# A change to a kernel

A Trainium2 kernel in raw Bass. Each change is traced through the code before it is run; then its result is given, and at the end why.

## The inputs

From the reference program:

~~~python
kernel_name = 'mk_adj_ffn_d1_adj_r2_10da6a'
_drawn_inputs = setup_inputs
def setup_inputs(seed: int=0):
    np.random.seed(seed)
    _w = jnp.asarray
    def _rec_inputs():
        import jax
        import jax.numpy as jnp
        _gk = jax.random.key(seed)
        x = -0.0002928 + 1 * jax.random.normal(jax.random.fold_in(_gk, 1), (128, 64, 128), jnp.float32)
        _a = jax.random.bernoulli(jax.random.fold_in(_gk, 2), 0.125, (64, 64))
        _a = jnp.logical_or(_a, jnp.swapaxes(_a, -1, -2))
        _a = jnp.logical_or(_a, jnp.eye(64, dtype=bool))
        adj = _a.astype(jnp.int32)
        return (x, adj)
    x, adj = _rec_inputs()
    def _L0_gnn_setup():
        import jax, jax.numpy as jnp
        import numpy as np
        ALPHA = 0.2
        key = jax.random.key(seed)
        k1, k2, k3, k4 = jax.random.split(key, 4)
        B, N, Din, Dout = (8, 1024, 128, 128)
        h = jax.random.normal(k1, (B, N, Din), dtype=jnp.float32)
        adj = jax.random.randint(k2, (N, N), 0, 2, dtype=jnp.int32)
        w_bound = float(np.sqrt(6.0 / (Din + Dout)))
        a_bound = float(np.sqrt(6.0 / (2 * Dout + 1)))
        W = jax.random.uniform(k3, (Din, Dout), dtype=jnp.float32, minval=-w_bound, maxval=w_bound)
        a = jax.random.uniform(k4, (2 * Dout, 1), dtype=jnp.float32, minval=-a_bound, maxval=a_bound)
        return {'h': h, 'adj': adj, 'W': W, 'a': a}
    _L0_gnn_all = _L0_gnn_setup()
    _L0_gnn_in = {k: v for k, v in _L0_gnn_all.items() if k in ('W', 'a')}
    del _L0_gnn_all
    def _L0_ffn_setup():
        import jax, jax.numpy as jnp
        import numpy as np
        B, S, D, H, E, K = (8, 4096, 128, 512, 8, 2)
        key = jax.random.key(seed)
        ks = jax.random.split(key, 7)
        s_in = 1.0 / np.sqrt(D)
        s_hid = 1.0 / np.sqrt(H)
        return {'x': jax.random.normal(ks[0], (B, S, D), dtype=jnp.float32), 'Wg': jax.random.uniform(ks[1], (E, D), jnp.float32, -s_in, s_in), 'bg': jax.random.uniform(ks[2], (E,), jnp.float32, -s_in, s_in), 'W1': jax.random.uniform(ks[3], (E, H, D), jnp.float32, -s_in, s_in), 'b1': jax.random.uniform(ks[4], (E, H), jnp.float32, -s_in, s_in), 'W2': jax.random.uniform(ks[5], (E, D, H), jnp.float32, -s_hid, s_hid), 'b2': jax.random.uniform(ks[6], (E, D), jnp.float32, -s_hid, s_hid)}
    _L0_ffn_all = _L0_ffn_setup()
    _L0_ffn_in = {k: v for k, v in _L0_ffn_all.items() if k in ('Wg', 'bg', 'W1', 'b1', 'W2', 'b2')}
    del _L0_ffn_all
    return {'x': x, 'adj': adj, 'L0_gnn_W': _L0_gnn_in['W'], 'L0_gnn_a': _L0_gnn_in['a'], 'L0_ffn_Wg': _L0_ffn_in['Wg'], 'L0_ffn_bg': _L0_ffn_in['bg'], 'L0_ffn_W1': _L0_ffn_in['W1'], 'L0_ffn_b1': _L0_ffn_in['b1'], 'L0_ffn_W2': _L0_ffn_in['W2'], 'L0_ffn_b2': _L0_ffn_in['b2']}
def setup_inputs(seed=0):
    import zlib
    import numpy as np
    out = dict(_drawn_inputs(seed))
    spreads = {}
    factors = {'L0_ffn_b1': 4.006, 'L0_ffn_b2': 3.186}
    for name, (base, spread) in spreads.items():
        noise = np.random.default_rng([zlib.crc32(name.encode()), seed]).standard_normal(out[name].shape)
        drawn = base * np.exp(spread * noise) if base else spread * noise
        out[name] = jnp.asarray(drawn.astype(out[name].dtype))
    for name, factor in factors.items():
        out[name] = (out[name] * factor).astype(out[name].dtype)
    return out
~~~

## The kernel

This version passes the check below. Parts that the changes do not touch are left out, as marked.

~~~python
import concourse.bass as bass
from concourse import mybir
from contextlib import ExitStack
F32 = mybir.dt.float32
F32R = mybir.dt.float32r
BF16 = mybir.dt.bfloat16
I32 = mybir.dt.int32
U32 = mybir.dt.uint32
ALU = mybir.AluOpType
ACT = mybir.ActivationFunctionType
AX = mybir.AxisListType.X
P = 128
NODES = 64
TOKENS = 128 * NODES
D = 128
H = 512
E = 8
SUB = 4
GROUP = SUB * P
GROUPS = TOKENS // GROUP
HC = H // P
WEIGHT, ID = D, D + 1
ROW = D + 2
# ... lines 24 to 26 left out
AHEAD = 4
BATCHES = [slice(0, 1), slice(1, AHEAD)]
BATCH = AHEAD - 1
# ... lines 30 to 44 stand in the diff
LOADS = 4
LEAD = 2
# ... lines 47 to 50 left out
C_EXPERT = C_BEFORE + P
# ... lines 52 to 70 stand in the diff
    with ctx:
        def sb(name, shape, dt=F32):
            return ctx.enter_context(nc.sbuf_tensor(name, shape, dt))
# ... lines 74 to 83 stand in the diff
        ident_b = sb("ident_b", [P, P], BF16)
# ... lines 85 to 102 left out
        w1_raw = sb("w1_raw", [P, E, H])
        w2_raw = sb("w2_raw", [P, E, HC, D])
        w1_hi = sb("w1_hi", [P, E, H], F32R)
        w1_lo = sb("w1_lo", [P, E, H], F32R)
        w2_hi = sb("w2_hi", [P, E, HC, D], F32R)
        w2_lo = sb("w2_lo", [P, E, HC, D], F32R)
        pad_rows = sb("pad_rows", [P, 2, SUB, ROW])
        x_all = sb("x_all", [P, GROUPS, SUB, D])
# ... lines 111 to 139 left out
        rows = [sb(f"rows{q}", [P, 2, SUB, ROW]) for q in range(2)]
# ... lines 141 to 144 left out
        gap = sb("gap", [P, SUB])
# ... lines 146 to 159 stand in the diff
        blocks_i = sb("blocks_i", [P, E], I32)
        blocks_r = sb("blocks_r", [P, E])
        blocks_m = sb("blocks_m", [P, E])
# ... lines 163 to 172 stand in the diff
        xl = sb("xl", [P, GROUP], F32R)
        meta = sb("meta", [P, META, SUB, 2])
        hr = [v[:, :, :].rearrange("p s d -> p (s d)") for v in (z, score, prob, prob_t)]
        hh = sb("hh", [P, HC, GROUP], F32R)
        hl = sb("hl", [P, HC, GROUP], F32R)
# ... lines 178 to 187 stand in the diff
        ps_gate_late = ps_setup[:, 128:128 + SUB * E]
        ps_x, ps_yt, ps_y = bank[0], bank[5], bank[6]
        ps_h = bank[1:5]
# ... lines 191 to 203 left out
        row_zeros = sem("row_zeros")
# ... lines 205 to 210 left out
        pads_ok = sem("pads_ok")
# ... lines 212 to 254 left out
        gap_ok = sem("gap_ok")
# ... lines 256 to 262 stand in the diff
        chosenb_ok = sem("chosenb_ok")
        rowid_ok = sem("rowid_ok")
        rowx_ok = sem("rowx_ok")
        rowp_ok = sem("rowp_ok")
        rank_ps = sem("rank_ps")
# ... lines 268 to 281 stand in the diff
        pairs_ok = sem("pairs_ok")
        pads_out = sem("pads_out")
        beyond_out = sem("beyond_out")
        xs_in = sem("xs_in")
        xs_ps = sem("xs_ps")
        xh_ok = sem("xh_ok")
        xl_ok = sem("xl_ok")
# ... lines 289 to 295 left out
        yb_ok = sem("yb_ok")
# ... lines 297 to 319 stand in the diff
            for t in range(end):
                at(t)
        def block_bound(eng, e):
            return eng.value_load(until_i[0:1, e:e + 1], min_val=SURE_BLOCKS + 1, max_val=MOST_BLOCKS)
# ... lines 324 to 334 stand in the diff
            eng.dma_start(xs[:, :, :], slots[bass.ds(first_row, GROUP), :].rearrange("(p s) r -> p s r", s=SUB)
                          ).then_inc(xs_in, 16)
        def sure_row(i):
            return i // 2 * CAP + i % 2 * GROUP
# ... lines 339 to 342 left out
        def _(sp):
            sp.dma_start(a_sb[:, :], a).then_inc(c_a, 16)
            sp.dma_start(cst[:, :], consts).then_inc(c_cst, 16)
            sp.dma_start(x_all[:, 0, :, :], x_groups[0]).then_inc(x_in[0], 16)
            sp.dma_start(wt_sb[:, :], wt).then_inc(c_wt, 16)
            sp.wait_ge(int_zeros, 1)
            sp.dma_start(adj_i[0:NODES, 0:NODES], adj).then_inc(c_adj0, 16)
            sp.dma_start(adj_i[NODES:P, NODES:P], adj).then_inc(c_adj1, 16)
            sp.dma_start(w_sb[:, :], w).then_inc(c_w, 16)
            sp.dma_start(x_all[:, 1, :, :], x_groups[1]).then_inc(x_in[1], 16)
            sp.dma_start(wg_sb[:, :], wg_t).then_inc(c_wg, 16)
            sp.dma_start(bg_sb[:, :], bg.partition_broadcast(P)).then_inc(c_bg, 16)
            for g in range(2, LOADS):
                sp.dma_start(x_all[:, g, :, :], x_groups[g]).then_inc(x_in[g], 16)
            with sp.Fori(1, GROUPS // LOADS) as m:
                for n in range(LOADS):
                    sp.wait_ge(x_in[n], 16 * m)
                    sp.dma_start(x_all[:, bass.ds(LOADS * m + n, 1), :, :],
                                 x_groups[bass.ds(LOADS * m + n, 1)].rearrange("g p s d -> p g s d")).then_inc(x_in[n], 16)
            sp.dma_start(w1_raw[:, :, :], w1_t).then_inc(c_w1, 16)
# ... lines 363 to 368 stand in the diff
                                         (SUB * g + SUB, 16 * 2 * SUB * m, 32 * g)]
                sp.wait_ge(xn2_ok, xn2_due)
                if later(m):
                    sp.wait_ge(rows_out[q], sent)
                if later(g):
# ... lines 374 to 379 stand in the diff
                for q in range(2):
# ... lines 381 to 386 left out
            sp.wait_ge(table_ok, 1)
            bounds = [SURE_BLOCKS]
# ... lines 389 to 391 left out
            for k in range(LEAD):
                sp.dma_start(slots[bass.ds(n + ((E - 1) * CAP + (k + 1) * GROUP), GROUP), :].rearrange("(p s) r -> p s r", s=SUB),
                             pad_rows[:, (E - 1) % 2, :, :]).then_inc(beyond_out, 16)
            for e in range(E - 1):
                bounds.append(block_bound(sp, e))
                sp.wait_ge(pads_out, 16 * max(e + 1, 2))
                with sp.Fori(bounds[e], bounds[e + 1]) as i:
                    row = nc.s_assert_within((i - bounds[e]) * GROUP + rest_row(e), rest_row(e), (e + 1) * CAP - GROUP,
                                             skip_runtime_bounds_check_because="an expert has at most TOKENS tokens")
                    load_block(sp, row, i)
            bounds.append(block_bound(sp, E - 1))
# ... lines 403 to 434 stand in the diff
                if gr is not None:
                    pool.wait_ge(slot_ok, gr + 1)
                    pool.wait_ge(rowx_ok, 32 * (gr + 1))
                    pool.sem_inc(stood, 1)
                    for k in range(2):
                        for j in range(SUB):
                            nc.gpsimd.indirect_dma_start(
                                out=slots, out_offset=bass.IndirectOffsetOnAxis(
# ... lines 443 to 483 stand in the diff
            act.wait_ge(c_cst, 16)
            nc.scalar.copy(act_scratch[:, :], cst[:, 0:1]).then_inc(yb_ok, FIRST)
            def high_halves(e):
# ... lines 487 to 490 left out
                nc.scalar.copy(w2_hi[:, bass.ds(e, 1), :, :].rearrange("p e c d -> p (e c d)"),
                               w2_raw[:, bass.ds(e, 1), :, :].rearrange("p e c d -> p (e c d)")).then_inc(hi_ok, 1)
# ... lines 493 to 535 left out
            def second_norm(gx, q):
# ... lines 537 to 539 left out
                for j in range(SUB):
                    nc.scalar.activation(xn2[q][:, j, :], x_all[:, bass.ds(gx, 1), j, :].rearrange("p g d -> p (g d)"), ACT.Identity, bias=shift[:, j:j + 1],
                                         scale=rstds[:, bass.ds(gx, 1), 0, j]).then_inc(xn2_ok, 1)
# ... lines 543 to 632 left out
            def pad(e):
                n = act.value_load(count_i[0:1, e:e + 1], min_val=0, max_val=TOKENS)
                act.dma_start(slots[bass.ds(n + e * CAP, GROUP), :].rearrange("(p s) r -> p s r", s=SUB),
                              pad_rows[:, e % 2, :, :]).then_inc(pads_out, 16)
            by_steps(act, step, GROUPS)
            drain()
            for i in range(2, SURE_BLOCKS):
# ... lines 640 to 645 left out
                if i == 3:
                    act.wait_ge(pads_ok, 2)
                    act.wait_ge(table_ok, 1)
# ... lines 649 to 651 left out
            bounds = [SURE_BLOCKS]
            for e in range(E):
# ... lines 654 to 656 left out
                with act.Fori(bounds[e], bounds[e + 1]) as i:
# ... lines 658 to 660 left out
                    if e == E - 1:
                        act.wait_ge(beyond_out, 16 * LEAD)
                        row = nc.s_assert_within((i - bounds[e]) * GROUP + (e * CAP + LEAD * GROUP), e * CAP + LEAD * GROUP,
                                                 (e + 1) * CAP + (LEAD - 1) * GROUP,
# ... lines 665 to 674 stand in the diff
            nc.vector.memset(sure[:, 0:SURE], 2.0)
# ... lines 676 to 681 stand in the diff
            nc.vector.memset(count_f[:, 0, :], 0.0).then_inc(start_ok, 1)
# ... lines 683 to 692 stand in the diff
            last.then_inc(a_rep_ok, 1)
# ... lines 694 to 698 left out
            def first_stats(b):
# ... lines 700 to 710 left out
                nc.vector.tensor_scalar(var1[:, BATCHES[b], :], mv1[:, BATCHES[b], :, 1], EPS, None, ALU.add).then_inc(var1_ok, 1)
            def first_rstd(b):
                n = BATCHES[b].stop - BATCHES[b].start
                dve.wait_ge(root1_ok, b + 1)
                nc.vector.tensor_tensor(square[:, 0:n, :], root[:, 0:n, :], root[:, 0:n, :], ALU.mult).then_inc(square1_ok, 1)
# ... lines 716 to 721 left out
            def add_counts(gr):
# ... lines 723 to 725 left out
                nc.vector.tensor_tensor(rank[:, :, :], ps_rank.rearrange("p (t e) -> p t e", t=SUB),
                                        base[:, :, :], ALU.add).then_inc(rank_ok, 1)
# ... lines 728 to 743 left out
            def write_slots(gr, q, m):
# ... lines 745 to 747 left out
                with nc.allow_low_precision(reason="one term of a sum is a slot's number, the others are zero"):
                    nc.vector.tensor_reduce(slot_i[q][:, :], slot_p[:, :, :, :].rearrange("p k t e -> p (k t) e"),
                                            AX, ALU.add).then_inc(slot_ok, 1)
# ... lines 751 to 755 left out
            def residual(gx):
                dve.wait_ge(u_ok, gx + 1)
                nc.vector.scalar_tensor_tensor(x_all[:, bass.ds(gx, 1), :, :].rearrange("p g s d -> p (g s) d"),
                                               u[:, :, :], -1.0,
                                               x_all[:, bass.ds(gx, 1), :, :].rearrange("p g s d -> p (g s) d"),
                                               ALU.add, ALU.add).then_inc(x2_ok, 1)
            def second_stats(gx):
                dve.wait_ge(x2_ok, gx + 1)
                dve.sem_inc(met, 1)
# ... lines 765 to 775 stand in the diff
                for j in range(SUB):
# ... lines 777 to 789 left out
            def choose(gl):
# ... lines 791 to 794 left out
                nc.vector.tensor_tensor(logit[:, :, :], gate.rearrange("p (t e) -> p t e", t=SUB),
                                        bg_sb[:, None, :].to_broadcast([P, SUB, E]), ALU.add).then_inc(logit_ok, 1)
                dve.wait_ge(logit_ok, gl + 1)
                dve.sem_inc(met, 1)
# ... lines 799 to 802 left out
                nc.vector.tensor_tensor(gap[:, :], top[:, :, 1], top[:, :, 0], ALU.subtract).then_inc(gap_ok, 1)
# ... lines 804 to 807 left out
                nc.vector.tensor_copy(top_f[:, :, :], top_i[:, :, 0:2].rearrange("p t k -> p k t")).then_inc(topf_ok, 1)
                dve.wait_ge(topf_ok, gl + 1)
# ... lines 810 to 818 stand in the diff
                    dve.wait_ge(rank_ps, gl)
                nc.vector.tensor_tensor(chosen_b[:, :, :], chosen[:, 0, :, :], chosen[:, 1, :, :], ALU.add
                                        ).then_inc(chosenb_ok, 1)
            def newton_1(gx):
                dve.wait_ge(root2_ok, gx + 1)
                n = norms(gx)
                nc.vector.tensor_tensor(square2[:, 0:n, :], root2[:, 0:n, :], root2[:, 0:n, :], ALU.mult).then_inc(square2_ok, 1)
# ... lines 826 to 830 left out
            def newton_3(gx):
# ... lines 832 to 835 left out
                nc.vector.scalar_tensor_tensor(rstds[:, bass.ds(gx, 1), 0:n, :].rearrange("p g k s -> p (g k) s"), square2[:, 0:n, :],
                                               1.5, root2[:, 0:n, :], ALU.add, ALU.mult).then_inc(rstd2_ok, 1)
# ... lines 838 to 842 left out
            def gap_sum(gl):
                dve.wait_ge(gape_ok, gl + 1)
                nc.vector.tensor_scalar(gap_1[:, :], gap_e[:, :], 1.0, None, ALU.add).then_inc(gap1_ok, 1)
            def first_weight(gl, q, m):
# ... lines 847 to 849 left out
                nc.vector.reciprocal(rows[1 - q][:, 0, :, WEIGHT], gap_1[:, :]).then_inc(p1_ok, 1)
            def second_weight(gl, q):
                dve.wait_ge(p1_ok, gl + 1)
# ... lines 853 to 864 stand in the diff
                    first_stats(0)
                if gr is not None:
# ... lines 867 to 869 left out
                if gx is not None and norms(gx) > 1:
                    of = gx + AHEAD
                    dve.wait_ge(x_in[of % LOADS], 16 * (of // LOADS + 1))
# ... lines 873 to 880 left out
                if g1 is not None:
                    dve.wait_ge(score_ok, g1 + 1)
                    nc.vector.tensor_reduce(neg_max[:, :], score[:, :, :], AX, ALU.max, negate=True).then_inc(neg_ok, 1)
# ... lines 884 to 886 left out
                if g0 is not None:
# ... lines 888 to 896 left out
                    if later(g0):
                        dve.wait_ge(xn1_ps, g0)
                    for j in range(SUB):
                        nc.vector.tensor_scalar(xn1[:, j, :], x_all[:, bass.ds(g0, 1), j, :].rearrange("p g d -> p (g d)"),
# ... lines 901 to 908 stand in the diff
                    choose(gl)
                if g1 is not None:
                    dve.wait_ge(exp_ok, SUB * g1 + SUB)
                    if later(g1):
# ... lines 913 to 945 left out
            def low_x(i):
                dve.wait_ge(xh_ok, i + 1)
                nc.vector.tensor_tensor(xl[:, :], ps_x[:, :], xh[:, :].bitcast(F32), ALU.subtract).then_inc(xl_ok, 1)
            def keep_meta(i):
# ... lines 950 to 961 stand in the diff
                                      ).then_inc(ys_ok, 1)
            def halve(i, c):
# ... lines 964 to 970 left out
                else:
# ... lines 972 to 983 stand in the diff
                                        ).then_inc(blocks_ok, 1)
                nc.vector.tensor_copy(count_i[:, :], count_f[:, GROUPS, :])
                dve.wait_ge(blocks_ok, 1)
                nc.vector.tensor_tensor(blocks_r[:, :], blocks_i[:, :], sure[:, :], ALU.subtract).then_inc(blocks_ok, 1)
# ... lines 988 to 996 stand in the diff
                last = GROUPS - 1
# ... lines 998 to 1001 left out
                low_x(0)
# ... lines 1003 to 1009 stand in the diff
                choose_both(last - 1)
# ... lines 1011 to 1021 left out
                add_bases(last - 1)
# ... lines 1023 to 1029 stand in the diff
                gap_sum(last)
                halve(1, 1)
                add_counts(last)
                add_bases(last)
# ... lines 1034 to 1040 stand in the diff
                write_slots(last, q, (t + 1) // 2)
                block_table()
            by_steps(dve, step, GROUPS + 1)
            drain()
# ... lines 1045 to 1104 stand in the diff
                for _ in range(n):
                    nc.tensor.matmul(tiles(ps_tp), ones_b[:, :], ones_b[:, None, :].to_broadcast([P, SUB, P]), start=True, stop=True)
# ... lines 1107 to 1275 left out
            pe.sem_inc(yt_ps, 1)
# ... lines 1277 to 1282 left out
            pe.wait_ge(table_ok, 1)
            bounds = [SURE_BLOCKS]
            for e in range(E):
                bounds.append(block_bound(pe, e))
                pe.wait_ge(lo_ok, e + 1)
# ... lines 1288 to 1300 stand in the diff
    from concourse.bass_utils import run_bass_kernel_spmd
    def laid(v):
# ... lines 1303 to 1309 stand in the diff
        "a": laid(np.asarray(L0_gnn_a).reshape(2, D).T),
        "wg_t": laid(np.asarray(L0_ffn_Wg).T),
        "bg": laid(np.asarray(L0_ffn_bg)),
        "w1_t": laid(w1.transpose(2, 0, 1)),
        "b1_t": laid(np.asarray(L0_ffn_b1).reshape(E, HC, P).transpose(2, 0, 1)),
        "w2_t": laid(w2.reshape(E, D, HC, P).transpose(3, 0, 2, 1)),
        "b2_t": laid(np.asarray(L0_ffn_b2).T),
        "consts": shape_constants(np),
# ... lines 1318 to 1324 stand in the diff
~~~

## The check

Each version is built for the chip and then run in the instruction-level simulator with its race detector on. The run must end, and the outputs must be finite and agree with the reference within bounds. A version can fail by a data race, a semaphore race, a deadlock, NaN or inf, wrong values, a read of memory that it has not written, or a refusal by the build. The simulator fills memory that was never written with NaN and refuses most reads of bytes that still belong to an earlier tile.

## Change 1, to the kernel above

~~~diff
--- before.py
+++ after.py
@@ -30,15 +30,13 @@
 FULL = TOKENS // GROUP
 BUFS = 4
 QUADS = 7
-POOL_SUMS = 4
-PE_SUMS = 7
-PE_FIRST = 4
 WARM_START, WARM_FIRST = 10, 8
 FILL_STEP, FILL_NORM = 3, 8
 SURE = 4
 SURE_BLOCKS = 2 * SURE
 SURE_GROUPS = 11
 MOST_BLOCKS = TOKENS * 2 // GROUP + 2 * E
+BLOCK_ROOM = 64
 STAGES = 5
 MASKED = -1e30
 META = 4
@@ -52,19 +50,19 @@
 C_BASE = C_EXPERT + 2 * SUB * E
 C_TOKEN = C_BASE + SUB * E
 C_PAD = C_TOKEN + 2 * SUB
-C_FULL = C_PAD + SUB
-C_END = C_FULL + FULL
+C_BLOCK = C_PAD + SUB
+C_END = C_BLOCK + BLOCK_ROOM
 def shape_constants(np):
     c = np.zeros((P, C_END), np.float32)
     c[:, C_IDENT:C_IDENT + P] = np.eye(P)
     c[:, C_BEFORE:C_BEFORE + P] = np.triu(np.ones((P, P)), 1)
     c[:, C_EXPERT:C_BASE] = np.tile(np.arange(E), 2 * SUB)
     c[:, C_BASE:C_TOKEN] = np.tile(np.arange(E) * CAP, SUB)
-    for k in range(2):
-        c[:, C_TOKEN + k * SUB:C_TOKEN + (k + 1) * SUB] = (np.arange(P)[:, None] * SUB + np.arange(SUB)[None, :]
-                                                           + k * TOKENS - GROUP)
-    c[:, C_PAD:C_FULL] = 2 * TOKENS + np.arange(P)[:, None] * SUB + np.arange(SUB)[None, :]
-    c[:, C_FULL:C_END] = GROUP * (np.arange(FULL) + 1)
+    rows = np.arange(P)[:, None] * SUB + np.arange(SUB)[None, :]
+    for q in range(2):
+        c[:, C_TOKEN + q * SUB:C_TOKEN + (q + 1) * SUB] = rows + (q - 2) * GROUP
+    c[:, C_PAD:C_BLOCK] = TOKENS + rows
+    c[:, C_BLOCK:C_END] = np.arange(BLOCK_ROOM)
     return c
 def gnn_moe_kernel(nc, x, adj, w, wt, a, wg_t, bg, w1_t, b1_t, w2_t, b2_t, consts, out):
     ctx = ExitStack()
@@ -74,10 +72,8 @@
         def sem(name):
             return ctx.enter_context(nc.semaphore(name))
         slots = nc.dram_tensor("expert_slots", [E * CAP + LEAD * GROUP, ROW], F32, kind="Internal").ap()
-        moe_rows = nc.dram_tensor("moe_rows", [2 * TOKENS + 2 * GROUP, D], F32, kind="Internal").ap()
-        moe_groups = moe_rows[0:2 * TOKENS, :].rearrange("(k g p s) d -> k g p (s d)", k=2, s=SUB, p=P)
-        x_groups = x.rearrange("(g s p) d -> g p s d", s=SUB, p=P)
-        out_groups = out.rearrange("(g s p) d -> g p s d", s=SUB, p=P)
+        x_groups = x.rearrange("(g p s) d -> g p s d", s=SUB, p=P)
+        out_groups = out.rearrange("(g p s) d -> g p s d", s=SUB, p=P)
         cst = sb("cst", [P, C_END])
         ident = cst[:, C_IDENT:C_IDENT + P]
         expert_no = cst[:, C_EXPERT:C_BASE].rearrange("p (k s e) -> p k s e", k=2, s=SUB)
@@ -146,14 +142,12 @@
         gap_e = sb("gap_e", [P, SUB])
         gap_1 = sb("gap_1", [P, SUB])
         top_f = sb("top_f", [P, 2, SUB])
-        above = sb("above", [P, SUB])
         chosen = sb("chosen", [P, 2, SUB, E])
         chosen_b = sb("chosen_b", [P, SUB, E], BF16)
         base = sb("base", [P, SUB, E])
         rank = sb("rank", [P, SUB, E])
         slot_p = sb("slot_p", [P, 2, SUB, E])
         slot_i = [sb(f"slot_i{q}", [P, 2 * SUB], I32) for q in range(2)]
-        token_f = sb("token_f", [P, 2, SUB])
         count_f = sb("count_f", [P, GROUPS + 1, E])
         count_i = sb("count_i", [P, E], I32)
         blocks_f = sb("blocks_f", [P, E])
@@ -163,10 +157,11 @@
         sure = sb("sure", [P, E])
         floor = sb("floor", [P, E])
         ones8 = sb("ones8", [P, E])
-        until_f = sb("until_f", [P, E])
+        until_f = sb("until_f", [P, E + 1])
         until_i = sb("until_i", [P, E + 2], I32)
-        late_f = sb("late_f", [P, GROUPS // 2 - 1, 2])
-        late_i = sb("late_i", [P, GROUPS // 2 - 1, 2], I32)
+        begun = sb("begun", [P, BLOCK_ROOM, E])
+        begin_f = sb("begin_f", [P, BLOCK_ROOM])
+        begin_i = sb("begin_i", [P, BLOCK_ROOM], I32)
         pairs_f = sb("pairs_f", [P, 1])
         xs = sb("xs", [P, SUB, ROW])
         xh = sb("xh", [P, GROUP], F32R)
@@ -178,10 +173,6 @@
         yb = sb("yb", [P, GROUP])
         ys = [hrelu, hexp, u, xn1]
         ysi = [sb(f"ysi{b}", [P, SUB], I32) for b in range(BUFS)]
-        def moe_in(k, g):
-            free = E if k == 0 else E - 1
-            home = ((w1_raw, w2_raw), (w1_hi, w1_lo, w2_hi))[k][g // free][:, g % free]
-            return home.bitcast(F32) if len(home.shape) == 2 else home.bitcast(F32).rearrange("p c d -> p (c d)")
         bank = [ctx.enter_context(nc.psum_tensor(f"bank{n}", [P, 512], F32)) for n in range(8)]
         ps_t1, ps_z, ps_wh, ps_tp, ps_av, ps_t3, ps_route, ps_setup = bank
         ps_gate, ps_rank, ps_count = ps_route[:, 0:SUB * E], ps_setup[:, 0:SUB * E], ps_setup[:, 64:64 + E]
@@ -256,7 +247,6 @@
         gape_ok = sem("gape_ok")
         gap1_ok = sem("gap1_ok")
         topf_ok = sem("topf_ok")
-        above_ok = sem("above_ok")
         p1_ok = sem("p1_ok")
         p2_ok = sem("p2_ok")
         chosen_ok = sem("chosen_ok")
@@ -268,14 +258,14 @@
         rank_ok = sem("rank_ok")
         met = sem("met")
         slotp_ok = sem("slotp_ok")
-        token_ok = sem("token_ok")
         slot_ok = sem("slot_ok")
         base_ok = sem("base_ok")
         count_ok = sem("count_ok")
         blocks_ok = sem("blocks_ok")
-        late_ok = sem("late_ok")
+        begin_ok = sem("begin_ok")
+        ids_ok = sem("ids_ok")
         landed = sem("landed")
-        pool_sum_ok = sem("pool_sum_ok")
+        x2_out = sem("x2_out")
         floor_ok = sem("floor_ok")
         sure_out = sem("sure_out")
         table_ok = sem("table_ok")
@@ -297,23 +287,15 @@
         yt_ps = sem("yt_ps")
         ys_ok = sem("ys_ok")
         stood = sem("stood")
-        sum_ok = sem("sum_ok")
-        pe_sum_ok = sem("pe_sum_ok")
-        final_ok = sem("final_ok")
-        out_ok = sem("out_ok")
-        due_met = sem("due_met")
-        moe_got, moe_got1 = ([sem(f"{n}{g}") for g in range(GROUPS)] for n in ("moe_got", "moe_got1_"))
         x_in = [sem(f"x_in{n}") for n in range(LOADS)]
         rows_out = [sem(f"rows_out{q}") for q in range(2)]
-        scattered = [sem(f"scattered{b}") for b in range(BUFS)]
+        added = [sem(f"added{h}") for h in range(2)]
         def tiles(ap):
             return ap[:, :].rearrange("p (t j) -> p t j", t=SUB)
         def later(n):
             return not isinstance(n, int) or n > 0
         def norms(gx):
             return 2 if not isinstance(gx, int) or gx + AHEAD < GROUPS else 1
-        pe_groups = range(PE_FIRST, PE_FIRST + PE_SUMS)
-        sum_banks = [bank[n] for n in range(8) if n != 5]
         def by_steps(eng, step, end=GROUPS + STAGES - 1):
             def at(t):
                 step(t, [t - n if 0 <= t - n < GROUPS else None for n in range(STAGES)], t % 2, t // 2)
@@ -324,11 +306,8 @@
         def pairs_and_rest(eng):
             eng.wait_ge(pairs_ok, 1)
             return [eng.value_load(until_i[0:1, E + n:E + n + 1], min_val=1, max_val=most) for n, most in ((0, 2 * E), (1, 2))]
-        def all_sent(eng, pairs, rest):
-            for b in range(2):
-                eng.wait_ge(scattered[b], pairs * (16 * SUB) + 16 * SUB * QUADS)
-            eng.wait_ge(scattered[2], rest * (16 * SUB) + 16 * SUB * QUADS)
-            eng.wait_ge(scattered[3], 16 * SUB * (QUADS + 1))
+        def rows_in(i):
+            return 16 * (SUB // 2) * i
         def load_block(eng, first_row, i):
             eng.wait_ge(xs_ps, i + FIRST)
             eng.wait_ge(meta_ok, i + FIRST)
@@ -363,6 +342,10 @@
             sp.dma_start(w2_raw[:, :, :, :], w2_t).then_inc(c_w2, 16)
             sp.dma_start(b1_sb[:, :, :], b1_t).then_inc(c_b1, 16)
             sp.dma_start(b2_sb[:, :], b2_t).then_inc(c_b2, 16)
+            sp.wait_ge(row_zeros, 1)
+            for k in range(2):
+                sp.dma_start(out[TOKENS + k * GROUP:TOKENS + (k + 1) * GROUP, :].rearrange("(p s) d -> p s d", s=SUB),
+                             pad_rows[:, k, :, 0:D]).then_inc(x2_out, 16)
             def pass_on(m, q):
                 g = 2 * m + q
                 xn2_due, sent, passed = [v if isinstance(v, int) else nc.snap(v) for v in
@@ -374,6 +357,8 @@
                     sp.wait_ge(rowx_ok, passed)
                 for k in range(2):
                     sp.dma_start(rows[q][:, k, :, 0:D], xn2[q][:, :, :]).then_inc(rowx_ok, 16)
+                sp.dma_start(out_groups[bass.ds(g, 1)].rearrange("g p s d -> p g s d"), x_all[:, bass.ds(g, 1), :, :]
+                             ).then_inc(x2_out, 16)
             for q in range(2):
                 pass_on(0, q)
             with sp.Fori(1, SURE_GROUPS // 2 + 1) as m:
@@ -403,32 +388,24 @@
             sp.wait_ge(pads_out, 16 * E)
             for n in range(LEAD):
                 load_block(sp, (E - 1) * CAP + n * GROUP, bounds[E - 1] + n)
-            def read_plane(k, g):
-                sp.dma_start(moe_in(k, g), moe_groups[k, g]).then_inc((moe_got, moe_got1)[k][g], 16)
-            sp.wait_ge(late_ok, 4)
-            for k in range(2):
-                for h in range(GROUPS // 2):
-                    due = bounds[E - 1 + k]
-                    if h < GROUPS // 2 - 1:
-                        due = sp.value_load(late_i[0:1, h:h + 1, k], min_val=1, max_val=MOST_BLOCKS)
-                    sp.wait_ge(landed, due)
-                    sp.sem_inc(due_met, 1)
-                    for g in (2 * h, 2 * h + 1):
-                        read_plane(k, g)
         @block.gpsimd
         def _(pool):
             nc.gpsimd.memset(adj_i[:, :], 0).then_inc(int_zeros, 1)
             nc.gpsimd.memset(pad_rows[:, :, :, :], 0.0).then_inc(row_zeros, 1)
             pool.wait_ge(c_cst, 16)
             pool.wait_ge(row_zeros, 1)
-            nc.gpsimd.tensor_copy(pad_rows[:, 0, :, ID].bitcast(I32), cst[:, C_PAD:C_FULL]).then_inc(pads_ok, 1)
-            nc.gpsimd.tensor_scalar(pad_rows[:, 1, :, ID].bitcast(I32), cst[:, C_PAD:C_FULL], float(GROUP), None, ALU.add).then_inc(pads_ok, 1)
+            nc.gpsimd.tensor_copy(pad_rows[:, 0, :, ID].bitcast(I32), cst[:, C_PAD:C_BLOCK]).then_inc(pads_ok, 1)
+            nc.gpsimd.tensor_scalar(pad_rows[:, 1, :, ID].bitcast(I32), cst[:, C_PAD:C_BLOCK], float(GROUP), None, ALU.add).then_inc(pads_ok, 1)
+            for q in range(2):
+                for k in range(2):
+                    last = nc.gpsimd.tensor_copy(rows[q][:, k, :, ID].bitcast(I32), cst[:, C_TOKEN + q * SUB:C_TOKEN + (q + 1) * SUB])
+            last.then_inc(ids_ok, 1)
             pool.wait_ge(pads_ok, 2)
             for n in range(LOADS):
                 pool.wait_ge(x_in[n], 16 * (GROUPS // LOADS))
             for i in range(SURE_BLOCKS):
                 nc.gpsimd.dma_start(slots[sure_row(i):sure_row(i) + GROUP, :].rearrange("(p s) r -> p s r", s=SUB),
-                                    pad_rows[:, i // 2 % 2, :, :]).then_inc(sure_out, 16)
+                                    pad_rows[:, i % 2, :, :]).then_inc(sure_out, 16)
             pool.wait_ge(sure_out, 16 * SURE_BLOCKS)
             def step(t, groups, q, m):
                 gr = groups[4]
@@ -443,41 +420,40 @@
                                     ap=slot_i[q][:, k * SUB + j:k * SUB + j + 1], axis=0),
                                 in_=rows[q][:, k, j, :], in_offset=None).then_inc(rows_out[q], 16)
             by_steps(pool, step)
-            def send_rows(i, b, landings=()):
+            def send_rows(i, b, expert_begins):
                 pool.wait_ge(ys_ok, i + (FIRST + 2))
+                if later(i):
+                    pool.wait_ge(added[0], rows_in(i))
+                if later(expert_begins):
+                    pool.wait_ge(added[1], expert_begins)
                 pool.sem_inc(stood, 1)
                 for t in range(SUB):
-                    if t == SUB // 2 and landings:
-                        for of, sent in landings:
-                            pool.wait_ge(scattered[of], sent * (16 * SUB))
+                    if t == SUB // 2:
+                        if later(i):
+                            pool.wait_ge(added[1], rows_in(i))
                         pool.sem_inc(landed, 1)
                     nc.gpsimd.indirect_dma_start(
-                        out=moe_rows, out_offset=bass.IndirectOffsetOnAxis(ap=ysi[b][:, t:t + 1], axis=0),
-                        in_=ys[b][:, t, :], in_offset=None).then_inc(scattered[b], 16)
-            def pool_sum(g):
-                pool.wait_ge(moe_got[g], 16)
-                x2 = x_all[:, g, :, :].rearrange("p s d -> p (s d)")
-                nc.gpsimd.tensor_tensor(x2, x2, moe_in(0, g), ALU.add).then_inc(pool_sum_ok, 1)
-            with pool.Fori(0, QUADS) as m:
+                        out=out, out_offset=bass.IndirectOffsetOnAxis(ap=ysi[b][:, t:t + 1], axis=0),
+                        in_=ys[b][:, t, :], in_offset=None, compute_op=ALU.add).then_inc(added[t // (SUB // 2)], 16)
+            def sends(i, b):
+                begins = pool.value_load(begin_i[0:1, bass.ds(i, 1)], min_val=rows_in(SURE_BLOCKS), max_val=rows_in(MOST_BLOCKS))
+                send_rows(i, b, begins)
+            pool.wait_ge(x2_out, 16 * (GROUPS + 2))
+            for i in range(SURE_BLOCKS):
+                send_rows(i, i % BUFS, rows_in(i // 2 * 2))
+            pool.wait_ge(begin_ok, 1)
+            with pool.Fori(SURE_BLOCKS // BUFS, QUADS) as m:
                 for b in range(BUFS):
-                    send_rows(BUFS * m + b, b)
-            for b in range(BUFS - 1):
-                pool.wait_ge(scattered[b], QUADS * (16 * SUB))
-            pool.sem_inc(landed, BUFS * QUADS - 1)
+                    sends(BUFS * m + b, b)
             pairs, rest = pairs_and_rest(pool)
+            with pool.Fori(0, rest) as r:
+                sends(r + BUFS * QUADS, 2)
             with pool.Fori(0, pairs) as n:
-                send_rows(2 * n + BUFS * QUADS, 0, ((3, QUADS), (1, n + QUADS)))
-                send_rows(2 * n + (BUFS * QUADS + 1), 1, ((0, n + (QUADS + 1)),))
-            with pool.Fori(0, rest) as r:
-                send_rows(2 * pairs + r + BUFS * QUADS, 2, ((1, pairs + QUADS), (2, r + QUADS)))
-            send_rows(2 * pairs + rest + BUFS * QUADS, 3)
-            pool.wait_ge(scattered[2], (rest + QUADS) * (16 * SUB))
-            pool.sem_inc(landed, 1)
-            pool_sum(GROUPS - POOL_SUMS)
-            pool.wait_ge(scattered[3], (QUADS + 1) * (16 * SUB))
-            pool.sem_inc(landed, 1)
-            for g in range(GROUPS - POOL_SUMS + 1, GROUPS):
-                pool_sum(g)
+                for b in range(2):
+                    sends(2 * n + rest + (BUFS * QUADS + b), b)
+            sends(2 * pairs + rest + BUFS * QUADS, 3)
+            for h in range(2):
+                pool.wait_ge(added[h], rows_in(2 * pairs + rest + (BUFS * QUADS + 1)))
         @block.scalar
         def _(act):
             nc.scalar.preload_act_table_set("natural_log_exp_and_others")
@@ -665,10 +641,6 @@
                                                  skip_runtime_bounds_check_because="an expert has at most TOKENS tokens")
                         load_block(act, row, i + LEAD)
                     result(i, e)
-            for g in range(GROUPS):
-                act.wait_ge(final_ok, g + 1)
-                act.dma_start(out_groups[g], x_all[:, g, :, :]).then_inc(out_ok, 16)
-            act.wait_ge(out_ok, 16 * GROUPS)
         @block.vector
         def _(dve):
             nc.vector.memset(ones_b[:, :], 1.0).then_inc(ones_ok, 1)
@@ -676,6 +648,7 @@
             nc.vector.memset(sure[:, SURE:E], 0.0)
             nc.vector.memset(floor[:, 0:SURE], 2.0 * GROUP)
             nc.vector.memset(floor[:, SURE:E], 0.0)
+            nc.vector.memset(until_f[:, 0:1], float(SURE_BLOCKS))
             nc.vector.memset(ones8[:, :], 1.0).then_inc(meta_ok, FIRST)
             nc.vector.memset(yb[:, :], 0.0).then_inc(ys_ok, FIRST + 1)
             nc.vector.memset(meta[:, :, :, :], 0.0)
@@ -683,10 +656,9 @@
             dve.wait_ge(c_cst, 16)
             nc.vector.tensor_copy(ident_b[:, :], ident)
             nc.vector.tensor_copy(before_b[:, :], cst[:, C_BEFORE:C_BEFORE + P])
-            nc.vector.tensor_copy(token_f[:, :, :], cst[:, C_TOKEN:C_PAD].rearrange("p (k s) -> p k s", k=2))
             nc.vector.tensor_copy(base[:, :, :], cst[:, C_BASE:C_TOKEN].rearrange("p (t e) -> p t e", t=SUB)).then_inc(base_ok, 1)
             dve.wait_ge(start_ok, 1)
-            nc.vector.tensor_copy(meta[:, META - 1, :, 1].bitcast(I32), cst[:, C_PAD:C_FULL])
+            nc.vector.tensor_copy(meta[:, META - 1, :, 1].bitcast(I32), cst[:, C_PAD:C_BLOCK])
             dve.wait_ge(c_a, 16)
             for k in range(2):
                 last = nc.vector.tensor_scalar(a_rep[:, k, :], ones_b[:, :], a_sb[:, k:k + 1], None, ALU.mult)
@@ -765,11 +737,6 @@
                 for j in range(SUB):
                     last = nc.vector.bn_stats(bn2[:, j, :], x_all[:, bass.ds(gx, 1), j, :].rearrange("p g d -> p (g d)"))
                 last.then_inc(stats2_ok, 1)
-            def next_tokens(gl):
-                if later(gl):
-                    dve.wait_ge(rowid_ok, gl)
-                    dve.wait_ge(token_ok, gl)
-                nc.vector.tensor_scalar(token_f[:, :, :], token_f[:, :, :], float(GROUP), None, ALU.add).then_inc(token_ok, 1)
             def second_var(gx):
                 dve.wait_ge(stats2_ok, gx + 1)
                 dve.sem_inc(met, 1)
@@ -810,9 +777,6 @@
                 nc.vector.tensor_tensor(chosen[:, :, :, :], expert_no,
                                         top_f[:, :, :, None].to_broadcast([P, 2, SUB, E]), ALU.is_equal
                                         ).then_inc(chosen_ok, 1)
-                if later(gl):
-                    dve.wait_ge(rowid_ok, gl)
-                nc.vector.tensor_tensor(above[:, :], top_f[:, 0, :], top_f[:, 1, :], ALU.is_gt).then_inc(above_ok, 1)
             def choose_both(gl):
                 dve.wait_ge(chosen_ok, gl + 1)
                 if later(gl):
@@ -853,12 +817,12 @@
                 nc.vector.tensor_tensor(rows[1 - q][:, 1, :, WEIGHT], gap_e[:, :], rows[1 - q][:, 0, :, WEIGHT], ALU.mult
                                         ).then_inc(p2_ok, 1)
             def row_ids(gl, q):
-                dve.wait_ge(token_ok, gl + 1)
-                dve.wait_ge(above_ok, gl + 1)
-                nc.vector.scalar_tensor_tensor(rows[1 - q][:, 0, :, ID].bitcast(I32), above[:, :], float(TOKENS), token_f[:, 0, :],
-                                               ALU.mult, ALU.add)
-                nc.vector.scalar_tensor_tensor(rows[1 - q][:, 1, :, ID].bitcast(I32), above[:, :], -float(TOKENS), token_f[:, 1, :],
-                                               ALU.mult, ALU.add).then_inc(rowid_ok, 1)
+                if later(gl):
+                    dve.wait_ge(rowid_ok, gl)
+                else:
+                    dve.wait_ge(ids_ok, 1)
+                ids = rows[1 - q][:, :, :, ID].bitcast(I32)
+                nc.vector.tensor_scalar(ids, ids, float(2 * GROUP), None, ALU.add).then_inc(rowid_ok, 1)
             def step(t, groups, q, m):
                 g0, g1, gx, gl, gr = groups
                 if isinstance(t, int) and t == 0:
@@ -901,8 +865,6 @@
                                                 mean_of[:, :, j], rstd_of[:, :, j],
                                                 ALU.subtract, ALU.mult
                                                 ).then_inc(xn1_ok, 1)
-                if gl is not None:
-                    next_tokens(gl)
                 if gx is not None:
                     second_var(gx)
                 if gl is not None:
@@ -950,12 +912,10 @@
                 dve.wait_ge(xs_in, 16 * (i + 1))
                 nc.vector.tensor_copy(meta[:, bass.ds(i & (META - 1), 1), :, :].rearrange("p n t k -> p (n t) k"),
                                       xs[:, :, WEIGHT:ROW]).then_inc(meta_ok, 1)
-            def weigh(i, b, sent):
+            def weigh(i, b):
                 kept = (i + META) & (META - 1)
                 dve.wait_ge(meta_ok, i + FIRST + 1)
                 dve.wait_ge(yt_ps, i + 2)
-                if later(sent):
-                    dve.wait_ge(scattered[b], sent * (16 * SUB))
                 nc.vector.tensor_tensor(ys[b][:, :, :], tiles(ps_yt), meta[:, bass.ds(kept, 1), :, 0].rearrange("p n t -> p (n t)")
                                         [:, :, None].to_broadcast([P, SUB, D]), ALU.mult)
                 nc.vector.tensor_copy(ysi[b][:, :], meta[:, bass.ds(kept, 1), :, 1].rearrange("p n t -> p (n t)").bitcast(I32)
@@ -972,12 +932,14 @@
                     dve.wait_ge(hh_odd_ok, HC // 2 * i + (c // 2 + 1))
                 nc.vector.tensor_tensor(hl[:, c, :], hr[c], hh[:, c, :].bitcast(F32), ALU.subtract
                                         ).then_inc(hl_ok, 1)
-            def turn(i, b, sent):
+            def turn(i, b, waits=()):
                 dve.wait_ge(ys_ok, i + 1 + FIRST)
                 for c in range(HC):
                     halve(i + 1, c)
                 low_x(i + 2)
-                weigh(i, b, sent)
+                for of, due in waits:
+                    dve.wait_ge(of, due)
+                weigh(i, b)
             def block_table():
                 dve.wait_ge(count_ok, GROUPS)
                 nc.vector.tensor_scalar(blocks_i[:, :], count_f[:, GROUPS, :], 0.5 * GROUP - 0.5, 1.0 / GROUP, ALU.add, ALU.mult
@@ -988,9 +950,9 @@
                 dve.wait_ge(blocks_ok, 2)
                 nc.vector.tensor_scalar(blocks_m[:, :], blocks_r[:, :], 1.0, None, ALU.max).then_inc(blocks_ok, 1)
                 dve.wait_ge(blocks_ok, 3)
-                nc.vector.tensor_tensor_scan(until_f[:, :], ones8[:, :], blocks_m[:, :], float(SURE_BLOCKS), ALU.mult, ALU.add).then_inc(blocks_ok, 1)
+                nc.vector.tensor_tensor_scan(until_f[:, 1:E + 1], ones8[:, :], blocks_m[:, :], float(SURE_BLOCKS), ALU.mult, ALU.add).then_inc(blocks_ok, 1)
                 dve.wait_ge(blocks_ok, 4)
-                nc.vector.tensor_copy(until_i[:, 0:E], until_f[:, :]).then_inc(table_ok, 1)
+                nc.vector.tensor_copy(until_i[:, 0:E], until_f[:, 1:E + 1]).then_inc(table_ok, 1)
             def drain():
                 t = GROUPS + 1
                 q, m = t % 2, t // 2
@@ -1003,7 +965,6 @@
                 elu_sum(last)
                 residual(last)
                 second_stats(last)
-                next_tokens(last - 1)
                 second_var(last)
                 halve(0, 0)
                 choose(last - 1)
@@ -1023,7 +984,6 @@
                 write_slots(last - 1, 1 - q, (t + 1) // 2)
                 halve(0, 3)
                 low_x(1)
-                next_tokens(last)
                 choose(last)
                 choose_both(last)
                 halve(1, 0)
@@ -1034,7 +994,7 @@
                 halve(1, 2)
                 halve(1, 3)
                 low_x(2)
-                weigh(0, 0, 0)
+                weigh(0, 0)
                 first_weight(last, 1 - q, (t + 1) // 2)
                 second_weight(last, 1 - q)
                 row_ids(last, 1 - q)
@@ -1045,60 +1005,43 @@
             for b in range(1, BUFS):
                 if b > 1:
                     low_halves(b)
-                turn(b, b, 0)
-            nc.vector.tensor_scalar(until_i[:, E:E + 1], until_f[:, E - 1:E], 0.5, 0.75 - FULL, ALU.mult, ALU.add
+                turn(b, b)
+            nc.vector.tensor_scalar(until_i[:, E:E + 1], until_f[:, E:E + 1], 0.5, 0.75 - FULL, ALU.mult, ALU.add
                                     ).then_inc(blocks_ok, 1)
             dve.wait_ge(blocks_ok, 5)
             nc.vector.tensor_copy(pairs_f[:, :], until_i[:, E:E + 1]).then_inc(blocks_ok, 1)
             dve.wait_ge(blocks_ok, 6)
-            nc.vector.scalar_tensor_tensor(blocks_f[:, 0:1], pairs_f[:, :], -2.0, until_f[:, E - 1:E], ALU.mult, ALU.add
+            nc.vector.scalar_tensor_tensor(blocks_f[:, 0:1], pairs_f[:, :], -2.0, until_f[:, E:E + 1], ALU.mult, ALU.add
                                            ).then_inc(blocks_ok, 1)
             dve.wait_ge(blocks_ok, 7)
             nc.vector.tensor_scalar(until_i[:, E + 1:E + 2], blocks_f[:, 0:1], float(BUFS * QUADS + 1), None, ALU.subtract
                                     ).then_inc(pairs_ok, 1)
-            nc.vector.tensor_scalar(late_f[:, :, :], count_f[:, 2:GROUPS:2, E - 2:E], float(GROUP - 1), 1.0 / GROUP, ALU.add, ALU.mult
-                                    ).then_inc(late_ok, 1)
-            dve.wait_ge(late_ok, 1)
-            nc.vector.tensor_scalar(late_i[:, :, :], late_f[:, :, :], 0.5 - 0.5 / GROUP, None, ALU.subtract).then_inc(late_ok, 1)
-            dve.wait_ge(late_ok, 2)
-            nc.vector.tensor_copy(late_f[:, :, :], late_i[:, :, :]).then_inc(late_ok, 1)
-            dve.wait_ge(late_ok, 3)
-            nc.vector.tensor_tensor(late_i[:, :, :], late_f[:, :, :], until_f[:, None, E - 3:E - 1].to_broadcast([P, GROUPS // 2 - 1, 2]), ALU.add
-                                    ).then_inc(late_ok, 1)
+            nc.vector.tensor_tensor(begun[:, :, :], cst[:, C_BLOCK:C_END][:, :, None].to_broadcast([P, BLOCK_ROOM, E]),
+                                    until_f[:, None, 0:E].to_broadcast([P, BLOCK_ROOM, E]), ALU.is_ge).then_inc(blocks_ok, 1)
+            dve.wait_ge(blocks_ok, 8)
+            nc.vector.tensor_tensor(begun[:, :, :], begun[:, :, :], until_f[:, None, 0:E].to_broadcast([P, BLOCK_ROOM, E]), ALU.mult
+                                    ).then_inc(blocks_ok, 1)
+            dve.wait_ge(blocks_ok, 9)
+            nc.vector.tensor_reduce(begin_f[:, :], begun[:, :, :], AX, ALU.max).then_inc(blocks_ok, 1)
+            dve.wait_ge(blocks_ok, 10)
+            nc.vector.tensor_scalar(begin_i[:, :], begin_f[:, :], float(rows_in(1)), None, ALU.mult
+                                    ).then_inc(begin_ok, 1)
             with dve.Fori(1, BUFS + 1) as m:
                 for b in range(BUFS):
-                    turn(BUFS * m + b, b, m)
+                    turn(BUFS * m + b, b, ((landed, BUFS * m + (b - 2)),))
                 low_halves(m + 3)
             with dve.Fori(BUFS + 1, QUADS) as m:
                 for b in range(BUFS):
-                    turn(BUFS * m + b, b, m)
+                    turn(BUFS * m + b, b, ((landed, BUFS * m + (b - 2)),))
             pairs, rest = pairs_and_rest(dve)
+            with dve.Fori(0, rest) as r:
+                i = r + BUFS * QUADS
+                turn(i, 2, ((added[0], rows_in(i)), (added[1], rows_in(i))))
             with dve.Fori(0, pairs) as n:
                 for b in range(2):
-                    turn(2 * n + (BUFS * QUADS + b), b, n + QUADS)
-            with dve.Fori(0, rest) as r:
-                turn(2 * pairs + r + BUFS * QUADS, 2, r + QUADS)
-            def low_sum(g):
-                dve.wait_ge(moe_got[g], 16)
-                x2 = x_all[:, g, :, :].rearrange("p s d -> p (s d)")
-                nc.vector.tensor_tensor(x2, x2, moe_in(0, g), ALU.add).then_inc(sum_ok, 1)
-            for g in range(PE_FIRST):
-                low_sum(g)
-            weigh(2 * pairs + rest + BUFS * QUADS, 3, QUADS)
-            for g in range(PE_FIRST + PE_SUMS, GROUPS - POOL_SUMS):
-                low_sum(g)
-            for g in range(GROUPS):
-                dve.wait_ge(moe_got1[g], 16)
-                x2 = x_all[:, g, :, :].rearrange("p s d -> p (s d)")
-                low = x2
-                if g in pe_groups:
-                    dve.wait_ge(pe_sum_ok, g - PE_FIRST + 1)
-                    low = sum_banks[g - PE_FIRST][:, :]
-                elif g >= GROUPS - POOL_SUMS:
-                    dve.wait_ge(pool_sum_ok, g - (GROUPS - POOL_SUMS) + 1)
-                else:
-                    dve.wait_ge(sum_ok, GROUPS - POOL_SUMS - PE_SUMS)
-                nc.vector.tensor_tensor(x2, low, moe_in(1, g), ALU.add).then_inc(final_ok, 1)
+                    i = 2 * n + rest + (BUFS * QUADS + b)
+                    turn(i, b, ((landed, i),))
+            weigh(2 * pairs + rest + BUFS * QUADS, 3)
         @block.tensor
         def _(pe):
             def warm(n):
@@ -1288,13 +1231,6 @@
                 with pe.Fori(bounds[e], bounds[e + 1]) as i:
                     expert_block(i, e)
             transpose_y(bounds[E] - 1)
-            pe.wait_ge(xh_ok, bounds[E] + 1)
-            pe.wait_ge(xl_ok, bounds[E] + 1)
-            for g in pe_groups:
-                tile = sum_banks[g - PE_FIRST][:, :]
-                pe.wait_ge(moe_got[g], 16)
-                nc.tensor.matmul(tile, ident, x_all[:, g, :, :].rearrange("p s d -> p (s d)"), start=True, stop=False)
-                nc.tensor.matmul(tile, ident, moe_in(0, g), start=False, stop=True).then_inc(pe_sum_ok, 1)
 def kernel(x, adj, L0_gnn_W, L0_gnn_a, L0_ffn_Wg, L0_ffn_bg, L0_ffn_W1, L0_ffn_b1, L0_ffn_W2, L0_ffn_b2):
     import numpy as np
     import concourse.bacc as bacc
@@ -1303,7 +1239,7 @@
         return np.ascontiguousarray(v)
     w1, w2 = np.asarray(L0_ffn_W1), np.asarray(L0_ffn_W2)
     arrays = {
-        "x": laid(np.asarray(x).reshape(TOKENS, D)),
+        "x": laid(np.asarray(x).reshape(GROUPS, SUB, P, D).transpose(0, 2, 1, 3).reshape(TOKENS, D)),
         "adj": laid(np.asarray(adj)),
         "w": laid(np.asarray(L0_gnn_W)),
         "wt": laid(np.asarray(L0_gnn_W).T),
@@ -1318,7 +1254,8 @@
     }
     nc = bacc.Bacc("TRN2", target_bir_lowering=False, num_devices=1)
     aps = {n: nc.dram_tensor(n, v.shape, mybir.dt.from_np(v.dtype), kind="ExternalInput").ap() for n, v in arrays.items()}
-    out = nc.dram_tensor("out", (TOKENS, D), F32, kind="ExternalOutput").ap()
+    out = nc.dram_tensor("out", (TOKENS + 2 * GROUP, D), F32, kind="ExternalOutput").ap()
     gnn_moe_kernel(nc, **aps, out=out)
     r = run_bass_kernel_spmd(nc, [arrays], core_ids=[0])
-    return r.results[0]["out"].reshape(128, NODES, D)
+    rows = r.results[0]["out"][0:TOKENS].reshape(GROUPS, P, SUB, D)
+    return laid(rows.transpose(0, 2, 1, 3)).reshape(128, NODES, D)
~~~

### Trace

1. The diff in order.
 - Constants: `C_BLOCK` holds 0..63; `C_TOKEN` becomes `rows + (q - 2) * GROUP`; `C_PAD` becomes `TOKENS + rows`.
 - DRAM: `moe_rows` goes; `out` gains 1024 spare rows; `x` and `out` take (g p s) order.
 - SBUF: `above`, `token_f`, `late_*` go; `begun`, `begin_f`, `begin_i` come; `until_f` has nine columns.
 - Semaphores: `added[2]`, `x2_out`, `begin_ok`, `ids_ok` replace the `scattered`, `moe_got` and sum families.
 - SP: zeros and x2 go to `out`; the plane reads go.
 - Pool: presets the `rows` IDs, alternates sure pads by `i % 2`, scatters with `compute_op=ALU.add`.
 - ACT and PE: final stores and sums go.
 - DVE: `row_ids` updates in place, `turn` takes waits, rest runs before pairs.
 - Host: transposes x and the result.

2. Layout. `x_all[p,g,s]` formerly held token g*512+s*128+p. The host transpose puts that token at row g*512+4p+s, and the (g p s) load puts it at `[p,g,s]` again. The output goes back by `reshape(GROUPS, P, SUB, D)` and `transpose(0, 2, 1, 3)`. The two agree, so graph packing is unchanged.

3. Row IDs. Does each group get its own number? Pool presets `rows[0]` to r-1024 and `rows[1]` to r-512. At t=3, gl=0, q=1, `rows[1 - q]` is `rows[0]`, giving r. gl=1 gives `rows[1]` r+512; gl=2 gives r+1024. In the drain t=17, q=1, `row_ids(last, 1 - q)` touches `rows[1]` for gl=15: -512+8*1024=7680=15*512. All correct.

4. Who orders the preset? The four copies end with `last.then_inc(ids_ok, 1)`; each Q7 core does its share in order, so the last completion covers all four. `row_ids(0)` waits `ids_ok`, and later calls wait `rowid_ok` at gl, which covers the read of the gl-2 value. Reuse of `rows` against the scatter DMA is guarded beside `first_weight`, whose wait lines are left out; `row_ids` still follows it in the drain as before. The removed `rowid_ok` wait in `choose` stood before `above`, which is gone, and `next_tokens` guarded only `token_f`.

5. x2 into `out`. The DMA in `pass_on` follows `xn2_ok`, whose producer reads `x_all` after `residual`. Nothing in the printed lines writes that group afterwards, since the final sums are removed. Count: two zero DMAs and sixteen groups give 18*16=288, and Pool waits `16 * (GROUPS + 2)`=288 before any add. The zero DMAs wait `row_zeros`, and the ID column being filled meanwhile is disjoint from `0:D`. This closes at the 288 wait.

6. Accumulates. The Trainium skill's DMA page warns that an accumulate reads and later writes its destination with nothing holding the bytes, so equal rows must be separated by a completion wait. Each block adds 32 to each of `added[0]` and `added[1]`.
 - Block 0: no wait. Block 1: `added[0] >= 32` first, `added[1] >= 32` at t=2. Block 2, a new expert: `added[1] >= 64` before its first row.
 - So only the first half of block i may overlap the second half of i-1, and only within one expert. A token is chosen at most once per expert, so token rows differ.

7. Can pads collide in that overlap? Sure blocks 2k and 2k+1 use IDs 8192.. and 8704.., from `i % 2`. In the rest of an expert only the final block carries pads, with 512 distinct IDs from `pad(e)`. The next expert waits for all earlier ones. Within one DMA the 128 IDs are distinct. No row meets itself.

8. The begin table. `until_f[0]`=8 from the memset; the scan fills columns 1..8. For index i, `is_ge`, multiply and max give the largest expert start not above i; times 32. With rest counts 2,2,...: i=8 gives 256, i=9 gives 256, i=10 gives 320. `blocks_ok` runs 1..4 in `block_table`, 5, 6, 7 after, then 8, 9, 10, matching the waits. Bounds 256 to 1536 hold, and `BLOCK_ROOM` 64 exceeds 48. `begin_ok` precedes the first `value_load`. Its operand has a register offset through `bass.ds(i, 1)`, a form not seen elsewhere in the printed `value_load` calls, though engine operands use it; whether the builder takes it stays a residual risk.

9. `ys` reuse. `landed`=k means Pool passed the t=2 wait of block k-1, so blocks up to k-2 are complete. `turn(4)` waits `landed >= 2`: block 0 complete, buffer 0 free. `turn(27)` waits 25: blocks to 23 complete, buffer 3 free.
 Rest: i=28 waits both `added` at 896, so all to 27 are complete; r=1, i=29 waits 928, so 28 is complete, buffer 2 free. Pairs: i waits `landed >= i`, so all to i-2 are complete, the same buffer's last block among them.
 The final `weigh` has no wait, but buffer 3 was last used by 27, and `turn(28)` already covered it because rest is at least 1.

10. Is there a cycle? Pool needs `ys_ok` for i; DVE needs at most Pool's t=2 of block i-1, or completion of i-1 in the rest loop, and both depend on already weighed blocks. `begin_i` is written after `turn(3)`, while Pool awaits it only after block 7. `turn(4)` needs two landings, which need no table. No cycle appears.

11. Semaphore ambiguity. When `added[0] >= 32*i` is tested, exactly 32*i has been issued, so only full completion meets it; the same holds at t=2. The expert wait is either already met or equal to the issued total. DVE's rest waits likewise equal the issued total, because Pool cannot send i before its weigh. `landed` rises only from Pool, in order.

12. Order and count. Pool and DVE both run rest before pairs with the same i and buffers; T=40 gives pairs 5, rest 1, final index 39. Pool's last waits take both `added` to 32*T, so the adds land before the end. Accumulate DMA is issued from Pool, the required engine. SBUF grows about 2.6 KB, with large removals elsewhere in DRAM only; the whole total cannot be formed here.

13. Forecast: no failing schedule was found. The riskiest access is the accumulate to `out`, closed by `pool.wait_ge(added[1], expert_begins)` with `pool.wait_ge(added[0], rows_in(i))`. Left over are the builder's handling of the dynamic `value_load` and the hidden guard at `first_weight`. A pass is expected.

Verdict before the run: it passes the check (chance of passing: 80 in 100).

### Result

The version failed with a semaphore race.

~~~text
SemaphoreRace: The program ends on core 0 but no engine of the core is ordered after these semaphore increments. Wait for each on core 0 before the program ends (a plain Pool drain also waits for Pool's own DMAs):
  semaphore $193 xs_in: Activation (I-2814) (incremented it to 608)
~~~

## Trying a fix

The message names the increment of `xs_in` to 608 by Activation's I-2814, which no engine has waited for at the end. Each load adds 16, so 608 is load 38. In the last expert, Activation calls `load_block(act, row, i + LEAD)`; with T as `bounds[E]`, the last index is T+1, which makes T+2 loads and T 36. DVE's last `low_x(i + 2)`, in `turn(T-2)`, needs only load index T, so the look-ahead load T+1 has no consumer. Before the change, Activation's output stores and `act.wait_ge(out_ok, 16 * GROUPS)` followed it, and likely ordered its completion through the same rings. Removing them exposed it. The end must wait for 16*(T+2). Activation holds T and issues the last load. Pool and SP already wait for `added`, `x2_out` and `pads_out`.

~~~diff
--- before.py
+++ after.py
@@ -642,4 +642,5 @@
                         load_block(act, row, i + LEAD)
                     result(i, e)
+            act.wait_ge(xs_in, bounds[E] * 16 + 16 * LEAD)
         @block.vector
         def _(dve):
~~~

With T=36 the new wait asks for 36*16+32=608, exactly the total of all loads, so Activation ends ordered after every `xs_in` increment. All 38 loads are issued before it and none waits on what follows, so no deadlock arises. It uses no SBUF and no new semaphore. What remains is the register expression, a form used by other waits, and a wrong value or a further unclosed increment that this message hid. Chance of passing: 84 in 100.

The patched version passed the check.

The run confirms that a wait for all 38 loads on Activation closes the only reported increment, and that it neither deadlocks nor exposes a second fault in this check; the patched version was not run on a chip. It cures the fault: the wait asks for the exact total and comes after Activation's last block, so no overlap between blocks and no part of the change is given up.

## Why change 1 failed

The rule, from the message, is that a DMA's increment such as this one must have an engine ordered after it by the program's end. What protected the surplus load before was likely the removed Activation tail: sixteen later stores on the same queue and a wait for all of them. The Trainium skill's DMA page says a semaphore write lands only after earlier writes from its SDMA engine.

Pool's closing `added` waits cover only scatters. PE's waits on `xs_in` stand in left-out lines; that none of them reaches 608 follows from the message. Nothing printed reads the surplus tile, so outputs look safe; whether an unfinished increment at program end harms a chip is not settled.

The trace in hindsight. Step 12 stopped short: "Pool's last waits take both `added` to 32*T, so the adds land before the end" is true of the adds, but the step asks nothing about other DMAs outstanding at the end. Step 1 recorded "ACT and PE: final stores and sums go", yet no later step asked what the removed `act.wait_ge(out_ok, 16 * GROUPS)` had closed.

The printed code allowed the count, by setting the last `load_block` index against the last `low_x`. Even the removed PE waits on `xh_ok` and `xl_ok`, at `bounds[E] + 1`, reached only block `bounds[E]`, so they did not cover the surplus load.

Step 13's "A pass is expected" was false: it placed the leftover risk in the dynamic `value_load` and in `first_weight`, and the fault was in neither. The patched version passed with both unchanged.

To carry over. When a change deletes an engine's closing DMAs and their wait, list every DMA that engine issued earlier, prefetches past the last block included, and for each one find a remaining wait (or, for Pool's own DMAs, a plain Pool drain) that its last increment is ordered before, whether that wait is on its own semaphore or on that of a later DMA.
